# A change to a kernel

A Trainium2 kernel in raw Bass. Each change is traced through the code before it is run; then its result is given, and at the end why.

## The inputs

The reference program's inputs, by name, type and shape:

~~~text
x: float32 [16, 128, 1024]
ctx_4096: float32 [16, 128, 1024]
L0_xattn_Wq: float32 [512, 128]
L0_xattn_Wk: float32 [512, 128]
L0_xattn_Wv: float32 [512, 128]
L0_xattn_Wo: float32 [128, 512]
L0_xattn_bo: float32 [128]
L0_xattn_g: float32 [1, 128, 1]
L0_ffn_qweight: int32 [512, 1024]
L0_ffn_scales: float32 [1024, 1]
L0_ffn_zeros: float32 [1024, 1]
L0_ffn_bias: float32 [1024]
~~~

## The kernel

This version passes the check below. Parts that the changes do not touch are left out, as marked.

~~~python
from contextlib import ExitStack
import numpy as np
import concourse.bass as bass
from concourse import mybir
F32 = mybir.dt.float32
F32R = mybir.dt.float32r
F16 = mybir.dt.float16
BF16 = mybir.dt.bfloat16
I32 = mybir.dt.int32
ALU = mybir.AluOpType
ACT = mybir.ActivationFunctionType
AX_X = mybir.AxisListType.X
P = 128
# ... lines 14 to 26 left out
def build(nc, x, ctx_in, wq, wk, wv, wo, bo, g, qweight, scales, zeros, bias, out):
    NB, DIM, N = x.shape
# ... lines 29 to 32 left out
    TC = N // P
# ... lines 34 to 39 left out
    with ExitStack() as ctx:
        def sb(name, shape, dt=F32):
            return ctx.enter_context(nc.sbuf_tensor(name, shape, dt))
        def psum(name, shape):
            return ctx.enter_context(nc.psum_tensor(name, shape, F32))
        def sem(name):
            return ctx.enter_context(nc.semaphore(name))
# ... lines 47 to 50 left out
        neg_half = sb("neg_half", [P, TC])
        eps_col = sb("eps_col", [P, 1])
        minus_col = sb("minus_col", [P, 1])
# ... lines 54 to 67 left out
        x_in = [sb(f"x_in{s}", [P, N]) for s in range(2)]
        c_in = [sb(f"c_in{s}", [P, N]) for s in range(2)]
        x_res = sb("x_res", [P, N])
        xn = sb("xn", [P, N])
        xn_hi = [sb(f"xn_hi{s}", [P, N], F16) for s in range(2)]
# ... lines 73 to 86 left out
        g_undo = sb("g_undo", [P, 1])
        gs_undo = sb("gs_undo", [P, 1])
        stats1 = sb("stats1", [P, 2, 6])
# ... lines 90 to 95 stand in the diff
        q_sum = sb("q_sum", [P, QR, HEADS])
        q_rec = sb("q_rec", [P, QR, HEADS])
        q_range = sb("q_range", [P, 2 * HEADS])
# ... lines 99 to 116 left out
        og = sb("og", [P, N])
# ... lines 118 to 120 left out
        x2 = sb("x2", [P, N])
# ... lines 122 to 124 left out
        rstd2 = sb("rstd2", [P, 1])
        nm2 = sb("nm2", [P, 1])
        nmr2 = sb("nmr2", [P, 1])
        rs2 = sb("rs2", [P, 1])
        x2n = og[:].rearrange("p (t r) -> p t r", t=2)
# ... lines 130 to 135 left out
        x2n_hi, x2n_lo = (spare[:].bitcast(F16)[:, h * N:(h + 1) * N] for h in range(2))
# ... lines 137 to 140 left out
        q_packed = [t[:].bitcast(I32) for t in (og, sq, spare, x2)]
# ... lines 142 to 181 left out
        x_loaded = [sem(f"x_loaded{s}") for s in range(2)]
        c_loaded = [sem(f"c_loaded{s}") for s in range(2)]
        xres_loaded = sem("xres_loaded")
# ... lines 185 to 192 stand in the diff
        chi_done = sem("chi_done")
        clo_done = sem("clo_done")
# ... lines 195 to 246 left out
        x2n_done = sem("x2n_done")
        rows_split = sem("rows_split")
        ident16_done = sem("ident16_done")
        rs_steps = sem("rs_steps")
# ... lines 251 to 259 left out
        x2hi_done = sem("x2hi_done")
# ... lines 261 to 264 left out
        def begun(value):
            return value > 0
        def loads(b, s):
            return 8 * (b - s) + 16
# ... lines 269 to 279 left out
        x2_next, x2_last, y_last = x_in[(NB - 2) % 2], xn, spare
# ... lines 281 to 283 left out
        def _(sp):
# ... lines 285 to 299 left out
            for k, src in enumerate((scales.rearrange("(t p) a -> t (p a)", p=P),
                                     zeros.rearrange("(t p) a -> t (p a)", p=P),
                                     bias.rearrange("(t p) -> t p", p=P))):
# ... lines 303 to 315 left out
            def turn_q(b, p, name):
                tok, turned, done, turned_sem = ((q_tok_hi, q_hi, qhi_done, qhi_turned) if name == "hi" else
# ... lines 318 to 321 left out
                elif name == "lo":
# ... lines 323 to 325 left out
            def turn_k(b, j, name):
                tok, turned, done, turned_sem = ((k_hi, k_t_hi, khi_done, khi_turned) if name == "hi" else
                                                 (k_lo, k_t_lo, klo_done, klo_turned))
                sp.wait_ge(done, TURNED * b + j + 1)
                if b > 0:
                    sp.wait_ge(m_ready, b)
                sp.dma_start_transpose(turned[:, :, j * P:(j + 1) * P], tok[j][:]).then_inc(turned_sem, 16)
            def iteration(i, s, do_a, do_c, do_f):
                a, c, f = i, i - 1, i - 2
                if i == NB:
                    turn_q(END, 3, "hi")
                    turn_q(END, 3, "lo")
                    for turned, tok, done, turned_sem in ((x2_hi, x2n_hi, x2hi_done, x2hi_turned),
# ... lines 339 to 347 left out
                if i == NB + 1:
                    for h in range(2):
                        sp.wait_ge(y_done, 2 * END + h + 1)
                        sp.dma_start(halves(out[END])[h], halves(y_last)[h]).then_inc(y_stored, 16)
# ... lines 352 to 359 stand in the diff
                        sp.wait_ge(w_converted, 2 * RC)
# ... lines 361 to 368 stand in the diff
                    turn_k(a, 1, "lo")
                if do_c:
                    turn_q(c, 3, "hi")
                    turn_q(c, 2, "lo")
                    turn_q(c, 3, "lo")
                if do_a:
# ... lines 375 to 378 left out
                    for p in range(2):
                        turn_q(a, p, "hi")
                        turn_q(a, p, "lo")
                if do_f and i != END:
                    sp.wait_ge(y_done, 2 * (f + 1))
                    sp.dma_start(out[f], y[:]).then_inc(y_stored, 16)
                if i == END:
                    turn_q(a, 2, "hi")
                    turn_q(a, 2, "lo")
            for i in range(FIRST, LAST):
                iteration(i, i % 2, 0 <= i < NB, 0 <= i - 1 < NB, 0 <= i - 2 < NB)
            sp.wait_ge(y_stored, 16 * (NB + 1))
        @block.gpsimd
        def _(pool):
            nc.gpsimd.memset(ident[:], 0.0).then_inc(consts_made, 1)
            nc.gpsimd.memset(ones[:], 1.0).then_inc(consts_made, 1)
            nc.gpsimd.memset(neg_half[:], -0.5).then_inc(consts_made, 1)
            nc.gpsimd.memset(eps_col[:], LN_EPS).then_inc(consts_made, 1)
            nc.gpsimd.memset(minus_col[:], -1.0).then_inc(consts_made, 1)
# ... lines 398 to 405 left out
            def iteration(i, s, do_n, do_a, do_c, do_f):
                n, a, c, f = i + 1, i, i - 1, i - 2
                def scale_q(b, p):
# ... lines 409 to 411 left out
                    nc.gpsimd.tensor_tensor(rec, rec, q_range[:], ALU.mult).then_inc(qfit_done, 1)
                    pool.wait_ge(qfit_done, 4 * b + p + 1)
                    nc.gpsimd.tensor_tensor(pair, pair, rec.unsqueeze(2).to_broadcast([P, 2 * HEADS, DH]),
                                            ALU.mult).then_inc(qs_done, 1)
                def low_c():
                    pool.wait_ge(chi_done, n + 1)
                    nc.gpsimd.tensor_tensor(c_lo[:], c_in[1 - s][:], c_hi[:].bitcast(F32),
# ... lines 419 to 427 stand in the diff
                        pool.wait_ge(qlo_turned[p - 2], 16 * (b + 1))
                    elif begun(16 * b):
                        pool.wait_ge(qlo_turned[p + 2], 16 * b)
                    nc.gpsimd.tensor_tensor(q_tok_lo[p % 2][:], q_exp[:, 2 * p:2 * p + 2, :].rearrange("p t d -> p (t d)"),
                                            q_tok_hi[p % 2][:], ALU.subtract).then_inc(qlo_done, 1)
                def low_k(b, j):
                    pool.wait_ge(khi_done, TURNED * b + j + 1)
                    if begun(b):
                        pool.wait_ge(klo_turned, 16 * TURNED * b)
# ... lines 437 to 442 stand in the diff
                def add_x2(h):
                    pool.wait_ge(att_done, 2 * c + h + 1)
                    if h == 0:
# ... lines 446 to 448 left out
                        else:
                            pool.wait_ge(x2n_done, c)
                    nc.gpsimd.tensor_tensor(halves(x2)[h], halves(og)[h], halves(x_res)[h], ALU.add).then_inc(x2_done, 1)
                def fit_norm():
                    pool.wait_ge(n2_moved, c + 1)
                    nc.gpsimd.tensor_tensor(rn[:], n2[:], neg_half[:], ALU.pow).then_inc(rn_done, 1)
                def split_rows():
                    both = rows_in[:, 1:3, :]
                    pool.wait_ge(rows_split, 1)
                    nc.gpsimd.tensor_tensor(both, both, row_parts[:, :, 0, :], ALU.subtract).then_inc(rows_split, 1)
                    pool.wait_ge(rows_split, 3)
                    nc.gpsimd.tensor_tensor(row_parts[:, :, 2, :], both, row_parts[:, :, 1, :],
                                            ALU.subtract).then_inc(rows_split, 1)
                def add_y(h):
                    pool.wait_ge(ymul_done, 2 * f + h + 1)
                    nc.gpsimd.tensor_tensor(halves(y)[h], halves(y)[h], halves(x2)[h], ALU.add).then_inc(y_done, 1)
                def fit_x2(b):
                    pool.wait_ge(stats2_done, b + 1)
                    if begun(b):
                        pool.wait_ge(x2n_done, b)
                    nc.gpsimd.tensor_tensor(ve2[:], mv2[:, 1:2], eps_col[:], ALU.add).then_inc(rstd2_steps, 1)
                    nc.gpsimd.tensor_tensor(nm2[:], mv2[:, 0:1], minus_col[:], ALU.mult).then_inc(rstd2_steps, 1)
                    pool.wait_ge(rstd2_steps, 4 * b + 1)
                    nc.gpsimd.tensor_tensor(rstd2[:], ve2[:], neg_half[:, 0:1], ALU.pow).then_inc(rstd2_steps, 1)
                    pool.wait_ge(rstd2_steps, 4 * b + 3)
                    nc.gpsimd.tensor_tensor(nmr2[:], nm2[:], rstd2[:], ALU.mult).then_inc(rstd2_steps, 1)
                if i == NB:
# ... lines 476 to 478 left out
                    nc.gpsimd.tensor_tensor(halves(y)[1], halves(y)[1], halves(x2)[1], ALU.add).then_inc(y_done, 1)
                    for h in range(HALVES):
                        part = slice(4 * h, 4 * h + 4)
                        pool.wait_ge(n2_moved, NB + h)
                        nc.gpsimd.tensor_tensor(rn[:, part], n2[:, part], neg_half[:, part], ALU.pow).then_inc(rn_done, 1)
                    fit_x2(END)
                    return
                if i == NB + 1:
                    return
                if i == FIRST:
                    fit_x()
                    low_c()
# ... lines 491 to 500 stand in the diff
                low_k(a, 1)
                if do_c:
# ... lines 503 to 510 left out
                if do_f:
# ... lines 512 to 514 left out
                if do_f and i != END:
# ... lines 516 to 518 left out
                if do_c and i != END:
                    fit_norm()
                low_q(a, 1)
                if i == END:
                    fit_norm()
                    scale_q(a, 2)
# ... lines 525 to 535 stand in the diff
            def set_up():
                act.wait_ge(wt_ready, 1)
                nc.scalar.activation(wk_hi[:], ps_ta[:], ACT.Copy).then_inc(whi_done, 1)
            def move_vo():
                act.wait_ge(vo_ready, 1)
                for q in range(2):
                    nc.scalar.activation(vo[:].rearrange("p (k q o) -> p q k o", q=2, o=P)[:, q],
                                         ps_o[q][:].rearrange("p (k o) -> p k o", k=HC), ACT.Copy).then_inc(vo_moved, 1)
            def convert_nibble(m, high):
                act.wait_ge(nibble_done, 2 * m + high + 1)
                nc.scalar.activation(w_int[:, high, m], nibble_of(m, high), ACT.Copy).then_inc(w_converted, 1)
            def iteration(i, s, do_n, do_a, do_c, do_f):
                n, a, c, f = i + 1, i, i - 1, i - 2
                def exp_k(b, sums, j):
                    act.wait_ge(kmax_done, 4 * b + j + 1)
                    bias = k_nmax[:, j:j + 1]
                    if j < TURNED:
                        if begun(b):
                            act.wait_ge(kexp_done, 4 * (b - 1) + j + 1)
                        nc.scalar.activation(k_bias[:, j:j + 1], bias, ACT.Identity,
                                             bias=k_lift[:]).then_inc(kbias_done, 1)
                        act.wait_ge(kbias_done, TURNED * b + j + 1)
                        bias = k_bias[:, j:j + 1]
# ... lines 559 to 564 left out
                    nc.scalar.activation(k_exp[:, j % 2, :], ps_k[:], ACT.Exp, bias=bias,
                                         accum_out=k_sum[:, sums, j:j + 1]).then_inc(kexp_done, 1)
                def high_k(b, j):
                    act.wait_ge(kexp_done, 4 * b + j + 1)
                    if begun(b):
                        act.wait_ge(khi_turned, 16 * TURNED * b)
                        act.wait_ge(klo_done, TURNED * (b - 1) + j + 1)
                    nc.scalar.activation(k_hi[j][:], k_exp[:, j, :], ACT.Copy).then_inc(khi_done, 1)
                def high_c():
                    act.wait_ge(c_loaded[1 - s], loads(n, 1 - s))
                    if begun(8 * n):
                        act.wait_ge(k_ready, 8 * n)
                    nc.scalar.activation(c_hi[:], c_in[1 - s][:], ACT.Copy).then_inc(chi_done, 1)
                def move_rs():
                    act.wait_ge(rs_ready, f + 1)
                    if begun(2 * f):
                        act.wait_ge(y_ready, 2 * f)
                    nc.scalar.activation(rs_t[:], ps_o[1][:, 0:P], ACT.Copy).then_inc(rs_moved, 1)
                def part_rows(part):
# ... lines 584 to 586 left out
                    nc.scalar.activation(row_parts[:, :, part, :], rows_in[:, 1:3, :], ACT.Copy).then_inc(rows_split, 1)
                def load_ahead():
                    if i == 1:
                        act.wait_ge(rows_placed, 16 * 12)
                    if do_c:
                        if begun(c):
                            act.wait_ge(x2_done, 2 * c)
# ... lines 594 to 609 stand in the diff
                def high_q(b, p):
                    act.wait_ge(qs_done, 4 * b + p + 1)
                    if p >= 2:
                        act.wait_ge(qhi_turned[p - 2], 16 * (b + 1))
                        act.wait_ge(qlo_done, 4 * b + p - 1)
                    elif begun(16 * b):
                        act.wait_ge(qhi_turned[p + 2], 16 * b)
                        act.wait_ge(qlo_done, 4 * b + p - 1)
                    nc.scalar.activation(q_tok_hi[p % 2][:], q_exp[:, 2 * p:2 * p + 2, :].rearrange("p t d -> p (t d)"),
                                         ACT.Copy).then_inc(qhi_done, 1)
                def move_tk(k):
                    t0, fc = 4 * (k % 2), k // 2
                    act.wait_ge(tk_ready, TK * a + k + 1)
                    if k == 0 and begun(a):
                        act.wait_ge(m_ready, a)
                    nc.scalar.activation(k_t[:, t0:t0 + 4, fc * P:(fc + 1) * P],
                                         (ps_ta, ps_tb)[k % 2][:].rearrange("p (t c) -> p t c", t=4),
                                         ACT.Copy).then_inc(tk_moved, 1)
                def move_tc(h):
# ... lines 629 to 631 left out
                    if h == 0 and begun(n - 1):
                        act.wait_ge(m_ready, n - 1)
                    nc.scalar.activation(c_t_hi[1 - s][:, 4 * h:4 * h + 4, :], turned, ACT.Identity,
                                         scale=c_fit[:]).then_inc(cthi_done, 1)
                    nc.scalar.activation(c_t[1 - s][:, 4 * h:4 * h + 4, :], turned, ACT.Identity,
                                         scale=c_fit[:]).then_inc(tc_moved, 1)
                def move_m(b):
                    act.wait_ge(m_ready, b + 1)
                    if begun(b):
# ... lines 641 to 644 left out
                    nc.scalar.activation(m_t[:], ps_m[:], ACT.Identity, scale=g_fit[:]).then_inc(m_moved, 1)
                def square(h):
# ... lines 647 to 650 left out
                    if h == 0 and begun(c):
# ... lines 652 to 654 left out
                    nc.scalar.activation(halves(sq)[h], ps_o[h][:], ACT.Square, bias=bo_col[:],
                                         scale=g_undo[:]).then_inc(sq_done, 1)
                def weigh(h):
                    if do_f and h == 0:
                        act.wait_ge(x2lo_done, f + 1)
                    nc.scalar.activation(halves(og)[h], ps_o[h][:], ACT.Identity, bias=bogs_col[:],
                                         scale=gs_undo[:]).then_inc(og_done, 1)
                def squares(h):
                    square(h)
                    weigh(h)
                def split_rs(b, total):
                    if begun(b):
                        act.wait_ge(rs_ready, b)
                    nc.scalar.activation(rs_parts[:, 0:3, 0], total[:].to_broadcast([P, 3]), ACT.Copy).then_inc(rs_steps, 1)
                    act.wait_ge(rs_steps, 4 * b + 1)
                    nc.scalar.activation(rs_rest[:], rs_parts[:, 0, 0:1], ACT.Identity, bias=total[:],
                                         scale=-1.0).then_inc(rs_steps, 1)
                    act.wait_ge(rs_steps, 4 * b + 2)
                    nc.scalar.activation(rs_parts[:, 0:3, 1], rs_rest[:].to_broadcast([P, 3]),
                                         ACT.Copy).then_inc(rs_steps, 1)
# ... lines 675 to 698 stand in the diff
                                         ACT.Copy).then_inc(wot_moved, 1)
                    act.wait_ge(wfit_steps, 3)
                    nc.scalar.activation(wq_hi[:], ps_q[:], ACT.Identity, scale=w_fit[:]).then_inc(whi_done, 1)
# ... lines 702 to 706 left out
                    high_k(n, 0)
                    return
                if i == NB:
                    move_m(c)
# ... lines 711 to 718 stand in the diff
                    weigh(1)
                    split_rs(f, rs2)
                    act.wait_ge(rs_ready, f + 1)
                    act.wait_ge(y_ready, 2 * f)
                    nc.scalar.activation(rs_t[:], ps_ta[:, 0:P], ACT.Copy).then_inc(rs_moved, 1)
                    return
                if i == NB + 1:
                    act.wait_ge(rstd2_steps, 4 * NB)
                    for h in range(HALVES):
                        nc.scalar.activation(x2n[:, h, :], x2_last[:].rearrange("p (r t) -> p t r", t=2)[:, h, :],
                                             ACT.Identity, bias=nmr2[:], scale=rstd2[:],
                                             accum_out=rs2_part[:, h:h + 1]).then_inc(x2n_done, 1)
                    act.wait_ge(y_ready, 2 * f)
                    for h in range(HALVES):
                        act.wait_ge(tx_ready, h + 1)
                        nc.scalar.activation(x2_hi[:, 4 * h:4 * h + 4, :],
                                             ps_o[h][:].rearrange("p (t c) -> p t c", t=4),
                                             ACT.Copy).then_inc(txhi_done, 1)
                    act.wait_ge(x2n_done, NB + 1)
                    nc.scalar.activation(rs2[:], rs2_part[:, 0:1], ACT.Identity,
                                         bias=rs2_part[:, 1:2]).then_inc(rs2_added, 1)
                    act.wait_ge(rs2_added, 1)
                    split_rs(f, rs2)
                    act.wait_ge(rs_ready, f + 1)
                    nc.scalar.activation(rs_t[:], ps_ta[:, 0:P], ACT.Copy).then_inc(rs_moved, 1)
                    return
                if i == 0:
# ... lines 746 to 748 left out
                    high_k(a, 1)
# ... lines 750 to 772 left out
                    exp_q(6)
                    high_q(a, 1)
# ... lines 775 to 780 stand in the diff
                    move_tc(0)
                    exp_k(n, 1 - s, 1)
                    move_tc(1)
# ... lines 784 to 795 stand in the diff
                    split_rs(f, rs2)
                exp_q(1)
# ... lines 798 to 801 left out
                if do_f:
# ... lines 803 to 813 left out
                if do_c:
                    squares(1)
                load_ahead()
# ... lines 817 to 824 stand in the diff
                if do_n:
                    move_tc(1)
# ... lines 827 to 832 left out
        def _(dve):
            def low_wk():
                dve.wait_ge(whi_done, 1)
                nc.vector.tensor_tensor(wk_lo[:], ps_ta[:], wk_hi[:].bitcast(F32), ALU.subtract).then_inc(wlo_done, 1)
            def low_wq():
                dve.wait_ge(whi_done, 2)
                nc.vector.scalar_tensor_tensor(out=wq_lo[:], in0=ps_q[:], scalar=w_fit[:], in1=wq_hi[:], op0=ALU.mult,
                                               op1=ALU.subtract).then_inc(wlo_done, 1)
            def set_up_rows():
                dve.wait_ge(rows_loaded, 48)
                scale, zero = rows_in[:, 0, :], rows_in[:, 1, :]
                nc.vector.reciprocal(inv_scale, scale).then_inc(zero_steps, 1)
                dve.wait_ge(zero_steps, 1)
                nc.vector.tensor_tensor(zero, zero, inv_scale, ALU.mult).then_inc(zero_steps, 1)
                dve.wait_ge(zero_steps, 2)
                nc.vector.tensor_scalar(zero, zero, ROUND, None, ALU.add).then_inc(zero_steps, 1)
                dve.wait_ge(zero_steps, 3)
                nc.vector.tensor_scalar(zero, zero, ROUND, -1.0, ALU.subtract, ALU.mult).then_inc(zero_steps, 1)
                row_bias = rows_in[:, 2, :]
                nc.vector.tensor_tensor(row_bias, row_bias, inv_scale, ALU.mult).then_inc(zero_steps, 1)
# ... lines 853 to 857 left out
            def set_up_top():
# ... lines 859 to 861 left out
                nc.vector.tensor_scalar(g_unit[:], v_top[:], UNIT_FLOOR, C_RANGE * P / G_RANGE, ALU.max,
                                        ALU.mult).then_inc(gfit_steps, 1)
                dve.wait_ge(gfit_steps, 1)
                nc.vector.reciprocal(g_fit[:], g_unit[:]).then_inc(gfit_steps, 1)
                nc.vector.tensor_scalar(g_back[:], g_unit[:], q_scale / Q_RANGE, None, ALU.mult).then_inc(gfit_steps, 1)
                dve.wait_ge(gfit_steps, 3)
                dve.wait_ge(gs_done, 1)
                nc.vector.tensor_scalar(gs_back[:], g_back[:], gs_col[:], None, ALU.mult).then_inc(gfit_steps, 1)
# ... lines 870 to 877 left out
            def iteration(i, s, do_n, do_a, do_c, do_f):
# ... lines 879 to 887 left out
                def shift_q(j):
                    heads = ps_q[:].rearrange("p (h d) -> p h d", h=HEADS)
                    dve.wait_ge(q_ready, 8 * a + j + 1)
                    if i == 0 and j == 2:
                        dve.wait_ge(vo_ready, 1)
                    nc.vector.tensor_reduce(q_nmax[:, j, :], heads, op=ALU.max, axis=AX_X,
                                            negate=True).then_inc(qmax_done, 1)
                    dve.wait_ge(qmax_done, 8 * a + j + 1)
                    if begun(4 * (a - 1) + j // 2 + 1):
                        dve.wait_ge(qlo_done, 4 * (a - 1) + j // 2 + 1)
                    nc.vector.tensor_tensor(q_exp[:, j, :].rearrange("p (h d) -> p h d", h=HEADS), heads,
                                            q_nmax[:, j, :].unsqueeze(2).to_broadcast([P, HEADS, DH]),
                                            ALU.add).then_inc(qsub_done, 1)
                def sum_q(b, p):
                    two = slice(2 * p, 2 * p + 2)
                    dve.wait_ge(qexp_done, 8 * b + 2 * p + 2)
                    nc.vector.tensor_reduce(q_sum[:, two, :], q_exp[:, two, :].rearrange("p t (h d) -> p t h d", h=HEADS),
                                            op=ALU.add, axis=AX_X).then_inc(qsum_done, 1)
                    dve.wait_ge(qsum_done, 4 * b + p + 1)
                    nc.vector.reciprocal(q_rec[:, two, :], q_sum[:, two, :]).then_inc(qrec_done, 1)
# ... lines 908 to 928 left out
                def stats_x2(source):
                    if begun(4 * c):
                        dve.wait_ge(rstd2_steps, 4 * c)
                    for h in range(HALVES):
                        dve.wait_ge(x2_done, 2 * c + h + 1)
                        nc.vector.bn_stats(stats2[:, h, :], halves(source)[h]).then_inc(stats2_part, 1)
                    dve.wait_ge(stats2_part, 2 * (c + 1))
                    nc.vector.bn_aggr(mv2[:], stats2[:].rearrange("p a b -> p (a b)")).then_inc(stats2_done, 1)
# ... lines 937 to 939 left out
                def undo_g():
# ... lines 941 to 943 left out
                    if do_c:
                        dve.wait_ge(og_done, 2 * (c + 1))
                    nc.vector.tensor_scalar(g_undo[:], c_unit[:], g_back[:], None, ALU.mult).then_inc(fit_steps, 1)
                    nc.vector.tensor_scalar(gs_undo[:], c_unit[:], gs_back[:], None, ALU.mult).then_inc(fit_steps, 1)
                def split_g(b):
                    dve.wait_ge(krec_done, b + 1)
                    dve.wait_ge(g_ready, b + 1)
                    if begun(2 * b):
                        dve.wait_ge(out_ready, 2 * b)
                    nc.vector.tensor_tensor(g_hi, ps_o[0][:].rearrange("p (c o) -> p c o", c=HC),
                                            k_rec[:].unsqueeze(2).to_broadcast([P, HC, P]),
                                            ALU.mult).then_inc(ghi_done, 1)
                    dve.wait_ge(ghi_done, b + 1)
                    for fc in range(HC):
                        nc.vector.scalar_tensor_tensor(out=g_lo[:, fc, :], in0=ps_o[0][:, fc * P:(fc + 1) * P],
                                                       scalar=k_rec[:, fc:fc + 1], in1=g_hi[:, fc, :],
                                                       op0=ALU.mult, op1=ALU.subtract).then_inc(glo_done, 1)
                def scale_y(h):
                    dve.wait_ge(y_ready, 2 * f + h + 1)
                    if h == 0 and begun(16 * f):
                        dve.wait_ge(y_stored, 16 * f)
                    nc.vector.tensor_tensor(halves(y)[h], ps_m[:], halves(scale_bc)[h],
                                            ALU.mult).then_inc(ymul_done, 1)
                def attend(b, h):
                    dve.wait_ge(rb_ready, 2 * b + h + 1)
                    dve.wait_ge(og_done, 2 * b + h + 1)
                    nc.vector.tensor_tensor(halves(og)[h], halves(og)[h], ps_o[h][:], ALU.mult).then_inc(att_done, 1)
                def add_x(b, h, x2_of):
                    if h == 0:
                        dve.wait_ge(xres_loaded, 16 * (b + 1))
                        dve.wait_ge(xnlo_done, NB)
                    dve.wait_ge(att_done, 2 * b + h + 1)
                    nc.vector.tensor_tensor(halves(x2_of)[h], halves(og)[h], halves(x_res)[h], ALU.add).then_inc(x2_done, 1)
                def write_y(b, h, y_of, x2_of):
# ... lines 978 to 980 left out
                    nc.vector.tensor_tensor(halves(y_of)[h], (ps_m, ps_q)[h][:], halves(scale_bc)[h],
                                            ALU.mult).then_inc(ymul_done, 1)
                    dve.wait_ge(ymul_done, 2 * b + h + 1)
# ... lines 984 to 989 stand in the diff
                def abs_c():
                    dve.wait_ge(c_loaded[1 - s], loads(n, 1 - s))
                    if begun(n):
                        dve.wait_ge(cabs_ready, n)
                    nc.vector.tensor_reduce(c_abs[:], c_in[1 - s][:], op=ALU.max, axis=AX_X,
                                            apply_absolute_value=True).then_inc(cabs_done, 1)
# ... lines 996 to 1002 stand in the diff
                    dve.wait_ge(stats1_part, 2 * (n + 1))
                def mean_x():
                    nc.vector.bn_aggr(mv1[:], stats1[:].rearrange("p a b -> p (a b)")).then_inc(stats1_done, 1)
# ... lines 1006 to 1022 stand in the diff
                                            apply_absolute_value=True).then_inc(wabs_done, 1)
                    low_wk()
                    dve.wait_ge(wabs_ready, 1)
                    nc.vector.tensor_reduce(w_top[:], ps_m[:, 0:P], op=ALU.max, axis=AX_X).then_inc(wfit_steps, 1)
                    dve.wait_ge(wfit_steps, 1)
                    nc.vector.tensor_scalar(w_unit[:], w_top[:], UNIT_FLOOR, 1.0 / W_RANGE, ALU.max,
                                            ALU.mult).then_inc(wfit_steps, 1)
# ... lines 1030 to 1037 left out
                if i == NB:
                    dve.wait_ge(y_ready, 2 * f)
                    nc.vector.tensor_tensor(halves(y)[1], ps_q[:], halves(scale_bc)[1], ALU.mult).then_inc(ymul_done, 1)
                    low_x2(f)
                    for h in range(HALVES):
                        dve.wait_ge(n2_ready, NB + h)
# ... lines 1044 to 1051 left out
                    dve.wait_ge(stats2_part, 2 * NB)
                    nc.vector.bn_aggr(mv2[:], stats2[:].rearrange("p a b -> p (a b)")).then_inc(stats2_done, 1)
                    write_y(f, 0, y, x2_next)
                    return
                if i == NB + 1:
                    for h in range(HALVES):
                        dve.wait_ge(txhi_done, h + 1)
                        nc.vector.tensor_tensor(x2_lo[:, 4 * h:4 * h + 4, :],
                                                ps_o[h][:].rearrange("p (t c) -> p t c", t=4),
                                                x2_hi[:, 4 * h:4 * h + 4, :], ALU.subtract).then_inc(txlo_done, 1)
                    write_y(f - 1, 1, y, x2_next)
# ... lines 1063 to 1065 left out
                if i == 0:
                    shift_q(0)
# ... lines 1068 to 1070 left out
                    shift_q(1)
                    pick_nibbles(0)
                    max_k(a, 2)
                    shift_q(2)
# ... lines 1075 to 1078 left out
                    shift_q(3)
                    set_up_gains()
                    shift_q(4)
                    set_up_top()
                    sum_q(a, 0)
                    invert_k()
                    shift_q(5)
                    abs_c()
                    sum_q(a, 1)
                    shift_q(6)
# ... lines 1089 to 1095 stand in the diff
                    max_k(n, 0)
                    split_g(a)
                    sum_q(a, 2)
                    max_k(n, 1)
                    low_tc(n, 1 - s, 0)
                    sum_q(a, 3)
                    return
                shift_q(0)
# ... lines 1104 to 1107 left out
                if do_f:
                    low_x2(f)
                shift_q(1)
                max_k(a, 3)
                shift_q(2)
                sum_q(a, 0)
                shift_q(3)
                if do_f:
# ... lines 1116 to 1120 left out
                shift_q(4)
                invert_k()
                sum_q(a, 1)
                if do_f and i != END:
                    scale_y(1)
                shift_q(5)
# ... lines 1127 to 1129 left out
                shift_q(6)
                undo_g()
                if do_c:
                    floor_n2()
                if i == END:
                    shift_q(7)
                    sum_q(a, 2)
                    sum_q(a, 3)
                    for h in range(HALVES):
                        attend(c, h)
                        add_x(c, h, x2_next)
                    split_g(a)
                    stats_x2(x2_next)
# ... lines 1143 to 1160 stand in the diff
            pe.wait_ge(consts_made, 11)
            pe.wait_ge(wqk_loaded, 32)
# ... lines 1163 to 1182 left out
            def iteration(i, s, do_n, do_a, do_c, do_f):
# ... lines 1184 to 1188 left out
                def project_k(b, j, parts=(0, 1)):
# ... lines 1190 to 1195 left out
                    if begun(4 * b + j):
# ... lines 1197 to 1200 left out
                def project_q(j):
                    tc = slice(j * P, (j + 1) * P)
                    if j == 0:
                        pe.wait_ge(xnhi_done, a + 1)
                        pe.wait_ge(xnlo_done, a + 1)
                        if a == 0:
                            pe.wait_ge(wlo_done, 2)
                    if begun(8 * a + j):
                        pe.wait_ge(qsub_done, 8 * a + j)
                    three(ps_q[:], xn_hi[s][:, tc], xn_lo[s][:, tc], wq_hi[:], wq_lo[:]).then_inc(q_ready, 1)
# ... lines 1211 to 1242 left out
                def mix_m(t0, t1):
                    if t0 == 0:
                        pe.wait_ge(khi_turned, 16 * TURNED * (a + 1))
                        pe.wait_ge(klo_turned, 16 * TURNED * (a + 1))
                        pe.wait_ge(tk_moved, TK * (a + 1))
                        pe.wait_ge(tc_moved, 2 * (a + 1))
                        pe.wait_ge(ctlo_done, 2 * (a + 1))
                        if i == 0:
                            pe.wait_ge(vtop_done, 1)
                        if do_c:
                            pe.wait_ge(m_moved, c + 1)
                        if do_f:
                            pe.wait_ge(ymul_done, 2 * (f + 1) - (i == END))
                    for t in range(t0, t1):
                        three(ps_m[:, 0:TURNED * P], c_t_hi[s][:, t, :], c_t_lo[s][:, t, :], k_t_hi[:, t, :],
                              k_t_lo[:, t, :], start=(t == 0), stop=False)
                        last = nc.tensor.matmul(ps_m[:, TURNED * P:], c_t[s][:, t, :], k_t[:, t, :], start=False,
                                                stop=(t == TC - 1))
                    if t1 == TC:
                        last.then_inc(m_ready, 1)
# ... lines 1263 to 1269 left out
                def spread_rn():
                    pe.wait_ge(rn_done, c + 1)
                    pe.wait_ge(og_done, 2 * (c + 1))
                    if do_n:
                        pe.wait_ge(ctop_done, n + 1)
                    for t in range(TC):
                        last = nc.tensor.transpose(ps_o[t // 4][:, (t % 4) * P:(t % 4 + 1) * P],
                                                   rn[:, t:t + 1].to_broadcast([P, P]), ident[:])
                        if t % 4 == 3:
                            last.then_inc(rb_ready, 1)
# ... lines 1280 to 1425 left out
                if i == 0:
# ... lines 1427 to 1440 left out
                    mix_m(0, 4)
# ... lines 1442 to 1444 left out
                    mix_m(4, 6)
                    project_q(7)
                    mix_m(6, TC)
# ... lines 1448 to 1461 left out
                if do_f:
# ... lines 1463 to 1465 left out
                if do_f:
# ... lines 1467 to 1470 left out
                if do_f and i != END:
                    feed_forward(1, (0, 1))
                project_q(5)
                if do_c:
# ... lines 1475 to 1478 left out
                if do_c:
                    norm_rows()
                if do_n:
                    spread_c()
# ... lines 1483 to 1493 stand in the diff
                mix_m(4, TC)
            pipeline(iteration)
# ... lines 1496 to 1510 left out
~~~

## The check

Each version is built for the chip and then run in the instruction-level simulator with its race detector on. The run must end, and the outputs must be finite and agree with the reference within bounds. A version can fail by a data race, a semaphore race, a deadlock, NaN or inf, wrong values, a read of memory that it has not written, or a refusal by the build. The simulator fills memory that was never written with NaN and refuses most reads of bytes that still belong to an earlier tile.

## Change 1, to the kernel above

~~~diff
--- before.py
+++ after.py
@@ -90,6 +90,8 @@
         mv1 = sb("mv1", [P, 2])
         ve1 = sb("ve1", [P, 1])
         rstd1 = sb("rstd1", [P, 1])
+        nm1 = sb("nm1", [P, 1])
+        nmr1 = sb("nmr1", [P, 1])
         QR = 8
         q_exp = sb("q_exp", [P, QR, HID])
         q_nmax = sb("q_nmax", [P, QR, HEADS])
@@ -185,8 +187,7 @@
         y_stored = sem("y_stored")
         stats1_part = sem("stats1_part")
         stats1_done = sem("stats1_done")
-        ve1_done = sem("ve1_done")
-        rstd1_done = sem("rstd1_done")
+        rstd1_steps = sem("rstd1_steps")
         xn_done = sem("xn_done")
         xnhi_done = sem("xnhi_done")
         xnlo_done = sem("xnlo_done")
@@ -352,8 +353,6 @@
                     return
                 if do_a:
                     turn_k(a, 0, "hi")
-                    turn_k(a, 0, "lo")
-                    turn_k(a, 1, "hi")
                 if do_f:
                     sp.wait_ge(x2hi_done, f + 1)
                     if f == 0:
@@ -361,8 +360,13 @@
                     else:
                         sp.wait_ge(y_ready, 2 * f)
                     sp.dma_start_transpose(x2_hi, x2n_hi).then_inc(x2hi_turned, 16)
+                if do_a:
+                    turn_k(a, 0, "lo")
+                if do_f:
                     sp.wait_ge(x2lo_done, f + 1)
                     sp.dma_start_transpose(x2_lo, x2n_lo).then_inc(x2lo_turned, 16)
+                if do_a:
+                    turn_k(a, 1, "hi")
                 if do_c:
                     turn_q(c, 2, "hi")
                 if do_a:
@@ -419,9 +423,14 @@
                                             ALU.subtract).then_inc(clo_done, 1)
                 def fit_x():
                     pool.wait_ge(stats1_done, n + 1)
-                    nc.gpsimd.tensor_tensor(ve1[:], mv1[:, 1:2], eps_col[:], ALU.add).then_inc(ve1_done, 1)
-                    pool.wait_ge(ve1_done, n + 1)
-                    nc.gpsimd.tensor_tensor(rstd1[:], ve1[:], neg_half[:, 0:1], ALU.pow).then_inc(rstd1_done, 1)
+                    if begun(n):
+                        pool.wait_ge(xn_done, n)
+                    nc.gpsimd.tensor_tensor(ve1[:], mv1[:, 1:2], eps_col[:], ALU.add).then_inc(rstd1_steps, 1)
+                    nc.gpsimd.tensor_tensor(nm1[:], mv1[:, 0:1], minus_col[:], ALU.mult).then_inc(rstd1_steps, 1)
+                    pool.wait_ge(rstd1_steps, 4 * n + 1)
+                    nc.gpsimd.tensor_tensor(rstd1[:], ve1[:], neg_half[:, 0:1], ALU.pow).then_inc(rstd1_steps, 1)
+                    pool.wait_ge(rstd1_steps, 4 * n + 3)
+                    nc.gpsimd.tensor_tensor(nmr1[:], nm1[:], rstd1[:], ALU.mult).then_inc(rstd1_steps, 1)
                 def low_q(b, p):
                     pool.wait_ge(qhi_done, 4 * b + p + 1)
                     if p >= 2:
@@ -437,6 +446,7 @@
                     nc.gpsimd.tensor_tensor(k_lo[j][:], k_exp[:, j, :], k_hi[j][:], ALU.subtract).then_inc(klo_done, 1)
                 def low_x():
                     pool.wait_ge(xnhi_done, n + 1)
+                    pool.wait_ge(xn_done, n + 1)
                     if begun(8 * a):
                         pool.wait_ge(q_ready, 8 * a)
                     nc.gpsimd.tensor_tensor(xn_lo[1 - s][:], xn[:], xn_hi[1 - s][:], ALU.subtract).then_inc(xnlo_done, 1)
@@ -491,10 +501,10 @@
                     low_x()
                     pool.wait_ge(gs_done, 1)
                     nc.gpsimd.tensor_tensor(bogs_col[:], bo_col[:], gs_col[:], ALU.mult).then_inc(bogs_done, 1)
-                    low_k(n, 0)
                     return
                 if do_f:
                     fit_x2(f)
+                low_k(a, 0)
                 if do_c:
                     scale_q(c, 2)
                     scale_q(c, 3)
@@ -525,11 +535,10 @@
                     scale_q(a, 3)
                     low_q(a, 2)
                     return
-                low_x()
-                low_k(n, 0)
                 if do_c:
                     add_x2(0)
                     add_x2(1)
+                low_x()
             pipeline(iteration)
         @block.scalar
         def _(act):
@@ -594,16 +603,25 @@
                         nc.scalar.dma_start(x_res[:], x[c]).then_inc(xres_loaded, 16)
                     if i < NB - 2:
                         act.wait_ge(xn_done, i + 1)
+                        act.wait_ge(xnhi_done, i + 1)
                         nc.scalar.dma_start(x_in[s][:], x[i + 2]).then_inc(x_loaded[s], 16)
                         act.wait_ge(clo_done, i + 1)
                         act.wait_ge(cabs_done, i + 1)
                         act.wait_ge(tc_ready, 2 * (i + 1))
                         nc.scalar.dma_start(c_in[s][:], ctx_in[i + 2]).then_inc(c_loaded[s], 16)
                 def high_x():
-                    act.wait_ge(xn_done, n + 1)
+                    act.wait_ge(rstd1_steps, 4 * (n + 1))
+                    act.wait_ge(x_loaded[1 - s], loads(n, 1 - s))
                     if begun(8 * a):
                         act.wait_ge(q_ready, 8 * a)
-                    nc.scalar.activation(xn_hi[1 - s][:], xn[:], ACT.Copy).then_inc(xnhi_done, 1)
+                        act.wait_ge(xnlo_done, n - 1)
+                    nc.scalar.activation(xn_hi[1 - s][:], x_in[1 - s][:], ACT.Identity, bias=nmr1[:],
+                                         scale=rstd1[:]).then_inc(xnhi_done, 1)
+                def norm_x():
+                    if begun(n):
+                        act.wait_ge(xnlo_done, n)
+                    nc.scalar.activation(xn[:], x_in[1 - s][:], ACT.Identity, bias=nmr1[:],
+                                         scale=rstd1[:]).then_inc(xn_done, 1)
                 def exp_q(j):
                     act.wait_ge(qsub_done, 8 * a + j + 1)
                     nc.scalar.activation(q_exp[:, j, :], q_exp[:, j, :], ACT.Exp, scale=w_unit[:]).then_inc(qexp_done, 1)
@@ -675,24 +693,26 @@
                     act.wait_ge(rs_steps, 4 * b + 3)
                     nc.scalar.activation(rs_parts[:, 0:3, 2], rs_parts[:, 0:3, 1], ACT.Identity, bias=rs_rest[:],
                                          scale=-1.0).then_inc(rs_steps, 1)
-                def normalise_x2():
+                def turned_x2():
+                    return (x2_next if f == NB - 2 else x2)[:].rearrange("p (r t) -> p t r", t=2)
+                def high_x2():
                     act.wait_ge(rstd2_steps, 4 * (f + 1))
-                    if begun(f):
-                        act.wait_ge(rs_steps, 4 * f)
-                    source = x2_next if f == NB - 2 else x2
-                    nc.scalar.activation(x2n, source[:].rearrange("p (r t) -> p t r", t=2), ACT.Identity,
-                                         bias=nmr2[:], scale=rstd2[:], accum_out=rs2[:]).then_inc(x2n_done, 1)
-                def high_x2():
-                    act.wait_ge(x2n_done, f + 1)
                     if f == 0:
                         act.wait_ge(w_converted, 2 * RC)
                     if begun(f):
                         act.wait_ge(x2hi_turned, 16 * f)
                         act.wait_ge(x2lo_done, f)
-                    nc.scalar.activation(x2n_hi, og[:], ACT.Copy).then_inc(x2hi_done, 1)
+                    nc.scalar.activation(x2n_hi.rearrange("p (t r) -> p t r", t=2), turned_x2(), ACT.Identity,
+                                         bias=nmr2[:], scale=rstd2[:]).then_inc(x2hi_done, 1)
+                def normalise_x2():
+                    if begun(f):
+                        act.wait_ge(rs_steps, 4 * f)
+                    nc.scalar.activation(x2n, turned_x2(), ACT.Identity, bias=nmr2[:], scale=rstd2[:],
+                                         accum_out=rs2[:]).then_inc(x2n_done, 1)
                 if i == FIRST:
                     high_x()
                     high_c()
+                    norm_x()
                     set_up()
                     act.wait_ge(wt_ready, 3)
                     nc.scalar.activation(wo_t, ps_tb[:].rearrange("p (k o) -> p k o", k=HC),
@@ -711,8 +731,8 @@
                     high_q(END, 3)
                     act.wait_ge(x2_done, 2 * c)
                     nc.scalar.dma_start(x_res[:], x[c]).then_inc(xres_loaded, 16)
+                    high_x2()
                     normalise_x2()
-                    high_x2()
                     square(0)
                     square(1)
                     weigh(0)
@@ -775,6 +795,7 @@
                     exp_q(7)
                     high_x()
                     move_m(a)
+                    norm_x()
                     load_ahead()
                     exp_k(n, 1 - s, 0)
                     high_k(n, 0)
@@ -784,12 +805,11 @@
                     return
                 if i > 1:
                     move_m(c)
-                high_k(a, 1)
                 if do_f:
+                    high_x2()
                     normalise_x2()
                 exp_q(0)
-                if do_f:
-                    high_x2()
+                high_k(a, 1)
                 exp_k(a, s, 2)
                 high_q(c, 2)
                 if do_f:
@@ -817,8 +837,9 @@
                 high_q(a, 1)
                 exp_q(6)
                 if do_n:
+                    high_x()
                     move_tc(0)
-                    high_x()
+                    norm_x()
                     exp_k(n, 1 - s, 0)
                     high_k(n, 0)
                 exp_q(7)
@@ -984,6 +1005,7 @@
                     nc.vector.tensor_tensor(halves(y_of)[h], halves(y_of)[h], halves(x2_of)[h], ALU.add).then_inc(y_done, 1)
                 def low_x2(b):
                     dve.wait_ge(x2hi_done, b + 1)
+                    dve.wait_ge(x2n_done, b + 1)
                     if begun(b):
                         dve.wait_ge(x2lo_turned, 16 * b)
                     nc.vector.tensor_tensor(x2n_lo, og[:], x2n_hi, ALU.subtract).then_inc(x2lo_done, 1)
@@ -996,7 +1018,7 @@
                 def stats_x():
                     dve.wait_ge(x_loaded[1 - s], loads(n, 1 - s))
                     if begun(n):
-                        dve.wait_ge(ve1_done, n)
+                        dve.wait_ge(rstd1_steps, 4 * n)
                         dve.wait_ge(xn_done, n)
                     for h in range(HALVES):
                         nc.vector.bn_stats(stats1[:, h, :], halves(x_in[1 - s])[h]).then_inc(stats1_part, 1)
@@ -1006,17 +1028,9 @@
                 def top_c():
                     dve.wait_ge(cabs_ready, n + 1)
                     nc.vector.tensor_reduce(c_top[:], ps_o[1][:, 0:P], op=ALU.max, axis=AX_X).then_inc(ctop_done, 1)
-                def norm_x():
-                    dve.wait_ge(rstd1_done, n + 1)
-                    if begun(n):
-                        dve.wait_ge(xnhi_done, n)
-                        dve.wait_ge(xnlo_done, n)
-                    nc.vector.tensor_scalar(xn[:], x_in[1 - s][:], mv1[:, 0:1], rstd1[:], ALU.subtract,
-                                            ALU.mult).then_inc(xn_done, 1)
                 if i == FIRST:
                     stats_x()
                     mean_x()
-                    norm_x()
                     abs_c()
                     dve.wait_ge(wt_ready, 2)
                     nc.vector.tensor_reduce(w_abs[:], ps_q[:], op=ALU.max, axis=AX_X,
@@ -1089,7 +1103,6 @@
                     stats_x()
                     mean_x()
                     shift_q(7)
-                    norm_x()
                     undo_g()
                     top_c()
                     fit_c()
@@ -1143,18 +1156,17 @@
                     return
                 top_c()
                 fit_c()
-                norm_x()
+                sum_q(a, 2)
                 max_k(n, 0)
-                sum_q(a, 2)
                 low_tc(n, 1 - s, 0)
-                shift_q(7)
                 if do_c:
                     for h in range(HALVES):
                         attend(c, h)
+                shift_q(7)
+                if do_c:
+                    stats_x2(x2)
                 max_k(n, 1)
                 sum_q(a, 3)
-                if do_c:
-                    stats_x2(x2)
             pipeline(iteration)
         @block.tensor
         def _(pe):
@@ -1483,11 +1495,12 @@
                     project_k(n, 0)
                 if i == END:
                     project_q(7)
-                mix_m(0, 4)
+                mix_m(0, 2)
+                if do_c:
+                    spread_rn()
                 if do_n:
                     project_q(7)
-                if do_c:
-                    spread_rn()
+                mix_m(2, 4)
                 if do_n:
                     transpose_c(1)
                     project_k(n, 1)
~~~

### Trace

1. Diff in order.
 - New `nm1`, `nmr1` ([P,1]).
 - `ve1_done`/`rstd1_done` merge into `rstd1_steps`, four per batch.
 - SP interleaves `turn_k(a,0,"lo")` and `turn_k(a,1,"hi")` with the x2 transposes.
 - `fit_x` has four Pool instructions and a wait on `xn_done`.
 - `low_x` also waits on `xn_done`.
 - `low_k(n,0)` becomes `low_k(a,0)` one iteration later; `low_x` follows `add_x2`.
 - `load_ahead` adds an `xnhi_done` wait.
 - `high_x` reads `x_in` directly; `norm_x` moves from VectorE to ScalarE.
 - `high_x2` reads x2 directly and precedes `normalise_x2`; `low_x2` adds an `x2n_done` wait.
 - `high_k(a,1)` follows `exp_q(0)`.
 - VectorE's tail is reordered; PE's `spread_rn` moves between `mix_m(0,2)` and `mix_m(2,4)`.

2. Can a `rstd1_steps` wait be met by the wrong increment? At n=0 the values are ve1→1, nm1→2, rstd1→3, nmr1→4, and at n=1 they are 5 to 8. The pow waits for 4n+1, which is ve1, since one engine posts in queue order. The Trainium skill states GpSimdE's queue is strict FIFO and completion needs all eight cores. The product waits for 4n+3, so nm1 and rstd1 have both landed. All increments come from Pool.

3. Overwrites of the statistics. `fit_x` for n≥1 waits `xn_done >= n`. The ScalarE readers of `rstd1`/`nmr1` for n-1 are `high_x` and then `norm_x`, and ScalarE is strict FIFO, so the later one's completion covers the earlier. `undo_g` shows the same dependence: its printed wait is `og_done`, while `g_undo` is read by the preceding `square`. `nm1`'s last reader is the nmr1 product, which ScalarE awaited at 4n before that `xn_done`. `mv1` is rewritten by `mean_x` after `stats_x` waited `rstd1_steps >= 4n`, so both Pool reads are over.

4. Who writes `xn` and `xn_hi`, and when? At FIRST (n=0): `high_x` waits for 4 and for `x_loaded`; `norm_x` follows. `low_x` waits for both, so its reads are ordered. At i=2 (n=3): `high_x` overwrites `xn_hi[1-s]`, last holding batch 1; its readers are project_q of batch 1 (`q_ready >= 16`, which is 8·2) and `low_x` of batch 1 (`xnlo_done >= n-1 = 2`). At i=0 the guard `begun(8*a)` is false, and that slot is fresh, so no wait is owed. `norm_x` overwrites `xn` after `xnlo_done >= n`, which is the previous `low_x`. The removed VectorE waits on `xnhi_done` and `xnlo_done` protected only the moved write. At the end `x2_last` is `xn`, and `add_x` keeps `dve.wait_ge(xnlo_done, NB)`.

5. Is `x_in[s]` refilled under a reader? `load_ahead` at i waits `xn_done` and `xnhi_done` at i+1, the two ScalarE readers of batch i. `stats_x` of that batch finished before `rstd1_steps`, hence before `high_x`. The alias `x2_next` is written after `xnlo_done >= NB`, which implies both reads are over.

6. x2 path. `high_x2` writes `x2n_hi` viewed `p (t r) -> p t r` from x2 viewed `p (r t) -> p t r`, matching what a copy of `og` gave. It retains the `w_converted`, `x2hi_turned` and `x2lo_done` waits. `normalise_x2` now runs after those, so writing `og`, also a packed-weight alias, is no earlier than before. `low_x2` reads both `og` and `x2n_hi` and waits on both. Could `fit_x2` overwrite `rstd2` under `high_x2`? It waits `x2n_done >= b`, posted by the later ScalarE instruction. The `add_x2` overwrite of x2 prints `x2n_done >= c` in one branch; the other branch's lines are left out. At i == NB the source is `x2_next` through `f == NB - 2`, unchanged.

7. The delayed `low_k(a,0)`. Counts: at i=0 it needs `khi_done >= 1`, from `high_k(n,0)` at FIRST; then `low_k(a,1)` gives `klo_done` 2. At i=1 it waits `khi_done >= 3` and `klo_turned >= 32`. END has its call before its return, so none is lost. `high_k(n,0)` at the end of iteration i waits `klo_done >= 2i+1` and `khi_turned >= 32(i+1)`, produced within iteration i. `exp_k(a,s,2)` rewrites k_exp slot 0; its waits are in lines left out. `low_k(a,0)` does not need that exp, since it depends on `fit_x2(f)`, the earlier `high_k`, and last trip's transposes.

8. SP circularity. Order for i≥2: khi0, x2hi, klo0, x2lo, khi1, qhi2, klo1. x2lo needs `low_x2`, after `shift_q(0)`, whose project_q needs the previous trip's `low_x`. khi1 needs `high_k(a,1)`, after `exp_q(0)`, which needs `shift_q(0)`. qhi2 needs `high_q(c,2)` after `exp_k(a,s,2)`; klo1 needs `low_k(a,1)`. None of the printed predecessors waits for `mix_m` of this trip. All transposes stay on SP, so no second transposing stream appears.

9. PE and VectorE tails. `mix_m(0,2)` needs those turns and `ymul_done`, posted by `scale_y(1)` earlier on VectorE. `spread_rn` then waits `rn_done` (`fit_norm`, ahead of `add_x2` on Pool), `og_done` from `squares(1)`, and `ctop_done` from `top_c`. VectorE reaches `top_c` before `attend`. `low_tc(n,..,0)` needs `move_tc(0)`, after `high_x`, which needs `fit_x`; `fit_x`'s call line is left out, but the removed VectorE `norm_x` waited for it before `low_tc` as well. `attend` then has its `rb_ready`. Does `project_q(7)` wait on something behind `attend`? It waits `qsub_done >= 8a+7`, from `shift_q(6)`, already past. `shift_q(7)`, `exp_q(7)`, `stats_x2` and `max_k(n,1)` follow without a loop.

10. Does `spread_rn` inside the accumulation of `mix_m` disturb it? It writes `ps_o[0]` and `ps_o[1]`, the products write `ps_m`; the skill limits clearing of written-bits to the addressed bank and quadrants. `ps_o[1]` was read by `top_c` and `weigh(1)`, both awaited. At END `do_n` is false, so no `ctop_done` is needed.

11. `low_x` after `add_x2`: `add_x2` waits `att_done`, and `attend` waits nothing from `low_x` of this trip. `stats_x2` waits `x2_done` from `add_x2`, so it is reachable. The END return comes before both.

12. Legality: `bias=nmr1[:]`, `scale=rstd1[:]` are fp32 [P,1] pointers, as in `normalise_x2`; the Pool operands are all SBUF. The high part is rounded from the same fp32 affine that `norm_x` writes, so the low residue stays consistent.

13. Forecast: no printed line leaves an access unordered or a wait unmet. The riskiest new access is `high_x` overwriting `xn_hi[1-s]`, closed by `act.wait_ge(xnlo_done, n - 1)` with the `q_ready` wait. The residual risk is `exp_k`'s unprinted wait on slot 0. The change should pass.

Verdict before the run: it passes the check (chance of passing: 85 in 100).

### Result

The version failed with a data race.

~~~text
RaceCondition: Single-core race (core 0)
READ(rs2) without proper synchronization with prior op WRITE(rs2) which is Activation instruction #101, but this READ is only synchronized with Activation instructions through #99.
Prior Instruction I-2096 : ACT Activation out=[dt.float32@og_set:[[1024, 128], [1, 1024]], dt.float32@rs2_set:[[1, 128], [1, 1]]] in=[dt.float32@x2_set:[[1024, 128], [1, 2], [2, 512]], dt.float32@nmr2_set:[[1, 128], [1, 1]], dt.float32@rstd2_set:[[1, 128], [1, 1]], 0] func=ActivationFunctionType.Identity  update:S[x2n_done]++1
Current Instruction I-2110 : ACT Activation out=[dt.bfloat16@rs_parts_set:[[128, 128], [32, 3]]] in=[dt.float32@rs2_set:[[1, 128], [0, 3]], 0, 1, 0] func=ActivationFunctionType.Copy  update:S[rs_steps]++1
~~~

## Trying a fix

The message pairs two ScalarE instructions. I-2096, Activation #101, is `normalise_x2`: its `accum_out` writes `rs2` and it posts `x2n_done`. I-2110 is the first copy of `split_rs`, reading `rs2` while synchronized only through #99. Since the source is `x2_set`, this is the pipelined call, not the one at `i == NB`. Formerly `high_x2` followed `normalise_x2` and its `act.wait_ge(x2n_done, f + 1)` ordered the write. The change removed that wait along with the read of `og`; queue order alone does not complete the accumulator write. A repair must await batch b's normalisation before `total` is read. The start of `split_rs` serves both the pipelined call and the exposed call at `i == NB`; the call at `NB + 1` already waits for more. The new `low_x` and `low_x2` waits cover their reads.

~~~diff
--- before.py
+++ after.py
@@ -682,4 +682,5 @@
                     weigh(h)
                 def split_rs(b, total):
+                    act.wait_ge(x2n_done, b + 1)
                     if begun(b):
                         act.wait_ge(rs_ready, b)
~~~

Each `normalise_x2` posts one `x2n_done`, so b + 1 includes the write of `rs2` for batch b. The increment comes earlier on the same queue and depends on nothing behind the wait, so no cycle arises. At `NB + 1` the engine has already waited for `NB + 1`, above b + 1 = NB. No space is added. The remaining risk is a second fault hidden so far, likely around the unprinted waits of `exp_k` or the reordered tails. Chance of passing: 85 in 100.

The patched version passed the check.

The run confirms that awaiting `x2n_done` at b + 1 orders the read of `rs2`; the patched version was not run on a chip. It cures the fault and gives up no part of the change. One claim is false: the call at `i == NB` is not "exposed", since `weigh(0)` first waits for `x2lo_done`, posted after `low_x2` waited for `x2n_done`. The wait is redundant there. The forecast's doubt about `exp_k` guessed at left-out lines.

## Why change 1 failed

The deciding rule comes from the message: in the check, queue order on ScalarE alone does not order a later read after an earlier instruction's write, here the accumulator's.

Chip: unclear. The Trainium skill's VectorE page reports a stale ScalarE accumulator output as the next op's `scale`; one intervening VectorE op removes the same-engine hazard. Here `exp_q(0)` and others intervene, and the reported read takes `rs2` as a stream input.

The trace in hindsight. Step 6 is incomplete, not false. It says `low_x2` "waits on both" and lists the waits `high_x2` "retains", but does not list the one it lost, `act.wait_ge(x2n_done, f + 1)`. It followed `og`, `x2n_hi` and `rstd2`, and no step looked at `rs2`, the second output of `normalise_x2`.

The printed code showed it: the removed line stands in the diff, `accum_out=rs2[:]` is in the new body, and `split_rs` opens with a wait on `rs_ready` alone. `split_rs` itself puts `rs_steps` waits between its ScalarE instructions, a sign that this engine's own results need a semaphore.

Step 13's claim that "no printed line leaves an access unordered" is therefore false. The residual risk it named, `exp_k`'s slot 0, is not what the message reports, and the patched version passed without touching it. Step 3 used ScalarE's FIFO order to carry an earlier instruction's completion through a later one's semaphore. That covers a waiter on the semaphore; it gives a later ScalarE reader nothing without a wait.

To carry over. When a change removes or moves a wait, one on the engine's own semaphore included, list every output of the instructions that it awaited, `accum_out` included, and find what now orders each later access to them, whether a direct wait or a chain through another engine.
